# A change to a kernel

A Trainium2 kernel in raw Bass. Each change is traced through the code before it is run; then its result is given, and at the end why.

## The inputs

From the reference program:

~~~python
kernel_name = 'mk_xattn_ffn_d1_seqx_r8_d5d75f'
~~~

The reference program's inputs, by name, type and shape:

~~~text
x: float32 [8, 56, 128]
ctx_1024: float32 [8, 1500, 128]
L0_xattn_Wq: float32 [128, 1024]
L0_xattn_Wk: float32 [128, 1024]
L0_xattn_Wv: float32 [128, 1024]
L0_xattn_Wo: float32 [1024, 128]
L0_ffn_phi_w: float32 [2048, 128]
L0_ffn_phi_b: float32 [2048]
L0_ffn_expert_w: float32 [64, 128, 128]
L0_ffn_expert_b: float32 [64, 128]
~~~

## The kernel

This version passes the check below. Parts that the changes do not touch are left out, as marked.

~~~python
from contextlib import ExitStack
import concourse.bass as bass
from concourse import mybir
F32 = mybir.dt.float32
F32R = mybir.dt.float32r
ALU = mybir.AluOpType
ACT = mybir.ActivationFunctionType
AX = mybir.AxisListType
def xattn_softmoe_kernel(
    nc: bass.Bass,
    x: bass.AP,
    ctx_1024: bass.AP,
# ... lines 13 to 21 left out
):
    B, T, D = x.shape
    M = ctx_1024.shape[1]
    INNER = Wq.shape[1]
    DH = 64
    HEADS = INNER // DH
    ROWS = HEADS * T
    NT = ROWS // 128
    NC = 12
    CK = M // NC
    KB = 3
# ... lines 33 to 35 left out
    PT = 2 * T
# ... lines 37 to 39 left out
    N_EXP, _, H = expert_w.shape
    SLOTS = phi_w.shape[0]
    P_SLOT = SLOTS // N_EXP
    NS = SLOTS // 128
    EPT = 128 // P_SLOT
    NQ = TOK // PT
    LC = SLOTS // 512
    BW = 256
    BR = SLOTS // BW
    assert ROWS == NT * 128 and NT == 7 and M == NC * CK and KW <= 512 and D == 128
    GROUPS = ((0, 2), (2, 5), (5, 7))
    NG = len(GROUPS)
    NP = 5
    PLACES = ((0, 1, 2, 3, 4, 0, 1), (3, 4, 0, 1, 2, 3, 4))
    def wait(eng, sem, value):
        if isinstance(value, int) and value <= 0:
            return
        eng.wait_ge(sem, value)
    with ExitStack() as ctx:
        def sem(name):
            return ctx.enter_context(nc.semaphore(name))
        def sb(name, shape, dt=F32):
            return ctx.enter_context(nc.sbuf_tensor(name, shape, dt))
        scores = ctx.enter_context(nc.psum_tensor("scores", [128, KB, 512], F32))
        turned = ctx.enter_context(nc.psum_tensor("turned", [128, 2, 512], F32))
        acc = ctx.enter_context(nc.psum_tensor("acc", [128, 512], F32))
        misc = ctx.enter_context(nc.psum_tensor("misc", [128, 2, 512], F32))
        ident = sb("ident", [128, 128])
        zero = sb("zero", [128, 1])
        neghalf = sb("neghalf", [128, NQ])
        x_sb = sb("x_sb", [PT, NQ, D])
        b_hl = sb("b_hl", [128, BW], F32R)
        pick = sb("pick", [128, BR], F32R)
# ... lines 73 to 79 stand in the diff
        lnrs = sb("lnrs", [PT, NQ])
        place = [(nc.sbuf_base + 63) // 64 * 64]
        def at(name, shape, dt, address):
            return nc.alloc_sbuf_tensor_at(name, shape, dt, offset=address)
        def nbytes(shape):
            n = 4
            for d in shape[1:]:
                n *= d
            return n
        def take(name, shape, dt=F32):
            address = place[0]
            place[0] += (nbytes(shape) + 31) // 32 * 32
            return at(name, shape, dt, address), address
        pT_h, pT_h_at = take("pT_h", [128, NP, NC, 128], F32R)
        pT_l, pT_l_at = take("pT_l", [128, NP, NC, 128], F32R)
        TILE = nbytes([1, NC, 128])
        prob0, prob_at = take("prob0", [128, M])
        prob = [prob0, take("prob1", [128, M])[0]]
        ctx_nh0, n0_at = take("ctx_nh0", [CK, NC, D], F32R)
        ctx_nl0, _ = take("ctx_nl0", [CK, NC, D], F32R)
        ctx_nh1, n1_at = take("ctx_nh1", [CK, NC, D], F32R)
        ctx_nl1, _ = take("ctx_nl1", [CK, NC, D], F32R)
        ctx_th1, t1_at = take("ctx_th1", [D, M], F32R)
        ctx_tl1, _ = take("ctx_tl1", [D, M], F32R)
        qk_h1, _ = take("qk_h1", [D, HEADS, T], F32R)
        qk_l1, _ = take("qk_l1", [D, HEADS, T], F32R)
# ... lines 106 to 117 stand in the diff
        rbc, rbc_at = take("rbc", [128, 384])
        small, _ = take("small", [128, 36])
        bankmax = small[:, 0:2 * KB].rearrange("p (u k) -> p u k", u=2)
        negmax, den, rden = small[:, 6:8], small[:, 8:22], small[:, 22:36]
        half_stat, _ = take("half_stat", [PT, P_SLOT])
# ... lines 123 to 129 stand in the diff
        KB4 = 4096
        wq_sb = at("wq_sb", [D, INNER], F32, pT_h_at)
        wk_sb = at("wk_sb", [D, INNER], F32, pT_h_at + KB4)
        wqT = at("wqT", [128, HEADS // 2, D], F32, pT_h_at + 2 * KB4)
        wkT = at("wkT", [128, HEADS // 2, D], F32, pT_h_at + 3 * KB4)
        xn = at("xn", [PT, NQ, D], F32, pT_h_at + 4 * KB4)
# ... lines 136 to 159 stand in the diff
        xt_var = at("xt_var", [128, NS], F32, rbc_at + 512)
        xt_rs = at("xt_rs", [128, NS], F32, rbc_at + 576)
        xt_nb = at("xt_nb", [128, NS], F32, rbc_at + 640)
# ... lines 163 to 174 left out
        setup_act = sem("setup_act")
        setup_dve = sem("setup_dve")
        ctx0_in = [sem(f"ctx0_in{k}") for k in range(KB)]
# ... lines 178 to 180 left out
        ctxT_pe = sem("ctxT_pe")
        ctxT_hi = sem("ctxT_hi")
        ctxT_lo = sem("ctxT_lo")
# ... lines 184 to 189 stand in the diff
        bmax_dve = sem("bmax_dve")
        negmax_dve = sem("negmax_dve")
        exp_act = sem("exp_act")
        turned_pe = sem("turned_pe")
        pT_hi = sem("pT_hi")
        pT_lo = sem("pT_lo")
        pv_pe = sem("pv_pe")
# ... lines 197 to 205 left out
        phi_in = sem("phi_in")
        ew_in = sem("ew_in")
        eb_in = sem("eb_in")
# ... lines 209 to 213 left out
        phi_cp = sem("phi_cp")
# ... lines 215 to 218 left out
        x2nT_act = sem("x2nT_act")
# ... lines 220 to 263 left out
        S0, S1, S2, T0, T1, ACC, M0, M1 = range(8)
# ... lines 265 to 272 left out
        def rounds_of_qk(t):
            return min(4, -(-(-(-128 * (t + 1) // T)) // 4))
# ... lines 275 to 281 left out
        def _(sp):
            sp.dma_start(x_sb[:, :, :], x_v).then_inc(x_in, 16)
            for k in range(KB):
                chunks = slice(CPB * k, CPB * k + CPB)
                sp.dma_start(ctx_raw[:, chunks, :], ctx_v[0][:, chunks, :]).then_inc(ctx0_in[k], 16)
            sp.dma_start(wv_sb[:, :], Wv).then_inc(wvo_in, 16)
            sp.dma_start(wo_sb[:, :, :], Wo.rearrange("(j p) n -> p j n", p=128)).then_inc(wvo_in, 16)
            def load_ctx(b):
                sp.wait_ge(ctxT_pe, KB * b)
                sp.wait_ge(ctx_nat, b)
                sp.dma_start(ctx_raw[:, :, :], ctx_v[b]).then_inc(ctx_in, 16)
            def spread_rden(n, a, grp):
# ... lines 294 to 296 left out
                sp.wait_ge(rden_dve, n)
                sp.dma_start(row.rearrange("(r t) -> r t", t=w), rden[:, a * NT + t0:a * NT + t1]).then_inc(rden_out, 16)
                sp.wait_ge(rden_out, 16 * n)
                wait(sp, oT_dve, n - 1)
                sp.dma_start(rbc[:, 0:128 * w], row.partition_broadcast(128)).then_inc(rbc_in, 16)
            load_ctx(1)
# ... lines 303 to 309 stand in the diff
                spread_rden(NG * b + 1, b % 2, 0)
# ... lines 311 to 317 stand in the diff
                             eb_v[n].partition_broadcast(P_SLOT)).then_inc(eb_in, 16)
            sp.wait_ge(pv_pe, NG * B)
            sp.dma_start(ew[:, :, :], expert_w.rearrange("n d h -> d n h")).then_inc(ew_in, 16)
            for part, (q0, q1) in enumerate(PARTS):
                sp.wait_ge(out_dve, part + 1)
                sp.dma_start(out_v[:, q0:q1, :], out_sb[:, q0:q1, :]).then_inc(stored, 16)
            sp.wait_ge(stored, 16 * len(PARTS))
        @block.gpsimd
        def _(pool):
            gp = nc.gpsimd
            gp.memset(ident[:, :], 0.0).then_inc(zeroed, 1)
            gp.memset(zero[:, :], 0.0).then_inc(zeroed, 1)
            gp.memset(neghalf[:, :], -0.5).then_inc(zeroed, 1)
            pool.wait_ge(zeroed, 3)
            gp.affine_select(out=ident[:, :], in_=ident[:, :], compare_op=ALU.not_equal,
# ... lines 333 to 335 left out
            gp.tensor_tensor(pick[:, :], ident[:, 0:BR], ident[:, 32:32 + BR], ALU.add).then_inc(pick_ready, 1)
            def split_ctx(b, a, first=False):
                if first:
                    for k in range(KB):
# ... lines 340 to 342 left out
                wait(pool, pv_pe, NG * (b - 1))
                gp.tensor_tensor(ctx_nh[a][:, :, :].rearrange("p j d -> p (j d)"),
                                 ctx_raw[:, :, :].rearrange("p j d -> p (j d)"),
                                 zero[0:CK, :].broadcast_to([CK, NC * D]), ALU.add).then_inc(nat_hi, 1)
# ... lines 347 to 361 stand in the diff
                                 ALU.pow).then_inc(ln_rs, 1)
            def by_expert(ap):
# ... lines 364 to 369 stand in the diff
            def dispatch_scale(q):
                pool.wait_ge(drec_dve, q + 1)
                gp.tensor_tensor(by_expert(disp[q]), by_expert(disp[q]),
                                 dsum[q][:, :].unsqueeze(2).broadcast_to([PT, N_EXP, P_SLOT]),
                                 ALU.mult).then_inc(disp_pool, 1)
            def combine_scale(q, end=SLOTS):
                pool.wait_ge(crec_dve, q + 1)
                part = comb[q][:, 0:end].rearrange("p (n s) -> p n s", s=P_SLOT)
                gp.tensor_tensor(part, part,
                                 csum[q][:, :].unsqueeze(1).broadcast_to([PT, end // P_SLOT, P_SLOT]),
                                 ALU.mult).then_inc(comb_pool, 1)
            def combine_shift(q, n0=0, n1=N_EXP):
                pool.wait_ge(cmax_dve, q + 1)
                if q == LAST:
                    pool.wait_ge(last_dsub, LC)
                gp.tensor_tensor(by_expert(comb[q])[:, n0:n1, :], by_expert(logit[q])[:, n0:n1, :],
                                 cmax[q][:, :].unsqueeze(1).broadcast_to([PT, n1 - n0, P_SLOT]),
                                 ALU.subtract).then_inc(csub_pool, 1)
            def last_scale(c):
                e0, e1 = EPB * c, EPB * c + EPB
                pool.wait_ge(last_drec, c + 1)
                gp.tensor_tensor(by_expert(disp[LAST])[:, e0:e1, :], by_expert(disp[LAST])[:, e0:e1, :],
                                 dsum[LAST][:, e0:e1].unsqueeze(2).broadcast_to([PT, EPB, P_SLOT]),
                                 ALU.mult).then_inc(last_disp, 1)
            def slot_root(r):
                pool.wait_ge(mv_dve, r + 1)
                ks = slice(4 * r, 4 * r + 4)
                gp.tensor_scalar(xt_nb[:, ks], xt_mv[:, ks, 0], -1.0, None, ALU.mult)
                gp.tensor_scalar(xt_var[:, ks], xt_mv[:, ks, 1], EPS, None, ALU.add).then_inc(var_pool, 1)
                pool.wait_ge(var_pool, r + 1)
                gp.tensor_tensor(xt_rs[:, ks], xt_var[:, ks], neghalf[:, 0:4], ALU.pow).then_inc(rs_pool, 1)
                pool.wait_ge(rs_pool, r + 1)
                gp.tensor_tensor(xt_nb[:, ks], xt_nb[:, ks], xt_rs[:, ks], ALU.mult).then_inc(nb_pool, 1)
# ... lines 403 to 409 stand in the diff
                             ALU.add).then_inc(bias_hi, 1)
            pool.wait_ge(bias_hi, 1)
            gp.tensor_tensor(b_hl[32:64, :], b_raw[32:64, :], b_hl[32:64, :].bitcast(F32),
# ... lines 413 to 430 stand in the diff
            combine_shift(1)
            root(3, 2, 3)
            dispatch_scale(1)
# ... lines 434 to 452 left out
        def _(pe):
            mm = nc.tensor.matmul
            tr = nc.tensor.transpose
            def turn_ctx(b, k, m, first=False):
                if first:
                    pe.wait_ge(ctx0_in[k], 16)
                else:
                    pe.wait_ge(ctx_in, 16 * b)
# ... lines 461 to 471 stand in the diff
                    last = tr(bank(k)[:, 128 * c:128 * c + 128], w[:, 128 * j:128 * j + 128], ident[:, :])
                last.then_inc(setup_pe, 1)
            def head_products(wT, right, r, k):
                p = DH * (r % 2)
                for c in range(4):
                    j = r // 2 * 4 + c
                    last = mm(bank(k)[:, 128 * c:128 * c + 128], wT[p:p + DH, j, :],
                              right[p:p + DH, j, :], start=True, stop=True)
                last.then_inc(setup_pe, 1)
            def head_pairs(wT, right, r, k0, k1):
                for c in range(4):
                    j = r // 2 * 4 + c
                    first = mm(bank(k0)[:, 128 * c:128 * c + 128], wT[0:DH, j, :], right[0:DH, j, :],
# ... lines 485 to 487 left out
                    second = mm(bank(k1)[:, 128 * c:128 * c + 128], wT[DH:128, j, :], right[DH:128, j, :],
# ... lines 489 to 503 left out
            pe.wait_ge(setup_act, 3)
            head_pairs(wqT, wkT, 0, T1, S0)
            pe.wait_ge(ctxT_lo, 1)
            turn_ctx(0, 2, 1, first=True)
# ... lines 508 to 514 stand in the diff
                hi = qk_h[a][:, :, :].rearrange("p h t -> p (h t)")[:, rows]
                lo = qk_l[a][:, :, :].rearrange("p h t -> p (h t)")[:, rows]
                for k in range(KB):
                    o = scores[:, k, 0:KW]
                    keys = slice(KW * k, KW * k + KW)
                    mm(o, hi, ctx_th[a][:, keys], start=True, stop=False)
                    mm(o, hi, ctx_tl[a][:, keys], start=False, stop=False)
                    mm(o, lo, ctx_th[a][:, keys], start=False, stop=True).then_inc(scores_pe, 1)
            def turn_probs(g, u, k):
                m = (KB * u + k) % 2
                wait(pe, pT_lo, KB * g + k - 1)
# ... lines 526 to 531 left out
                last.then_inc(turned_pe, 1)
            def context_product(b, grp, chunks, by_bank=False):
# ... lines 534 to 538 left out
                if chunks[0] == 0:
                    if not by_bank:
                        pe.wait_ge(pT_lo, KB * (b * NT + t1))
                    pe.wait_ge(ctx_nat, b + 1)
                    wait(pe, oT_dve, NG * b + grp)
                for j in chunks:
                    if by_bank and j % CPB == 0:
                        pe.wait_ge(pT_lo, KB * (b * NT + t1 - 1) + j // CPB + 1)
# ... lines 547 to 550 left out
                if chunks[-1] == NC - 1:
                    last.then_inc(pv_pe, 1)
            def spread_last_rden():
                t0, t1 = GROUPS[2]
                for t in range(t0, t1):
                    last = tr(misc[:, 0, 128 * (t - t0):128 * (t - t0) + 128],
                              rden[:, NT + t:NT + t + 1].broadcast_to([128, 128]), ident[:, :])
                last.then_inc(rbc_pe, 1)
            def project(r):
                for h in range(8 * r, 8 * r + 8):
                    last = mm(misc[:, 1, 0:PT].rearrange("p (b t) -> p b t", b=2), wvo[:, h, :],
                              oT[:, :, h, :], start=(h == 0), stop=(h == HEADS - 1))
                return last
            def turn_phi(n, k):
                for c in range(4):
                    last = tr(bank(k)[:, 128 * c:128 * c + 128], phi_sb[:, 4 * n + c, :], ident[:, :])
                last.then_inc(phi_pe, 1)
            def turn_y(q, k):
                pe.wait_ge(y_act, q + 1)
                tr(bank(k)[0:PT, 0:D], yT[:, PT * q:PT * q + PT], ident[:, :]).then_inc(yturn_pe, 1)
# ... lines 571 to 573 left out
            def logits(q, c):
                o = bank(LOGIT_BANKS[q][c])[0:PT, :]
                mm(o, x2nT[:, PT * q:PT * q + PT], phiT[:, 512 * c:512 * c + 512], start=True, stop=False)
                for e in range(512 // BW):
                    row = 512 // BW * c + e
                    last = mm(o[:, BW * e:BW * e + BW], pick[:, row:row + 1].broadcast_to([128, PT]),
                              b_hl[:, :], start=False, stop=(e == 512 // BW - 1))
# ... lines 581 to 589 stand in the diff
                if b in (2, 4, 6) and t == 6:
                    turn_y((b - 2) // 2, M1)
                if b in (3, 5, 7) and t == 1:
                    turn_x2n((b - 3) // 2, M1)
                if b == B - 1 and t == 2:
                    pe.wait_ge(x2nT_act, 3)
                    logits(2, 0)
                if b == B - 1 and t == 3:
                    pe.wait_ge(logit_act, 2 * LC + 1)
# ... lines 599 to 624 stand in the diff
                    pe.wait_ge(phi_cp, LC)
                    pe.wait_ge(bias_lo, 1)
                    pe.wait_ge(pick_ready, 1)
                    logits(i - 1, 0)
                if b in (3, 5) and t == 5:
# ... lines 630 to 636 stand in the diff
                if b == B - 1 and t == 3:
                    pe.wait_ge(logit_act, 2 * LC + 2)
                    logits(2, 3)
# ... lines 640 to 646 stand in the diff
                if a == 0 and b > 0 and t == 5:
                    project(1).then_inc(y_pe, 1)
            def share(b, t):
# ... lines 650 to 658 left out
            def half(b, first=False):
                i, a = b // 2, b % 2
                for t in range(NT):
                    g = b * NT + t
                    before = g > 0
# ... lines 664 to 673 stand in the diff
                        turn_probs(g - 1, u, 1)
# ... lines 675 to 681 stand in the diff
                            turn_weight(wv_sb, 0, ACC)
# ... lines 683 to 694 stand in the diff
                            pe.wait_ge(qk_lo, 3)
                            head_products(wvT, wo_sb, 2, M0)
                            pe.wait_ge(qk_lo, 4)
                            turn_ctx(1, 0, 1)
                        if t == 3:
                            pe.wait_ge(setup_act, 7)
                            head_products(wvT, wo_sb, 1, ACC)
                            pe.wait_ge(setup_dve, 6)
                            turn_ctx(1, 1, 0)
                            pe.wait_ge(ctxT_lo, KB + 1)
                            head_products(wvT, wo_sb, 3, M1)
                        if t == 4:
                            pe.wait_ge(setup_dve, 7)
                            turn_ctx(1, 2, 1)
                            pe.wait_ge(setup_act, 8)
# ... lines 710 to 728 left out
            def turn_comb(q):
                pe.wait_ge(comb_pool, q + 1)
                for r in range(4):
# ... lines 732 to 735 left out
                    elif q == 2:
                        pe.wait_ge(logit_act, 3 * LC + r + 1)
# ... lines 738 to 747 left out
            pe.wait_ge(logit_act, 2 * LC + 3)
            pe.wait_ge(rden_dve, NG * B)
# ... lines 750 to 754 left out
            pe.wait_ge(logit_act, 3 * LC)
            pe.wait_ge(oT_dve, NG * B)
# ... lines 757 to 765 left out
            pe.wait_ge(x2nT_act, NQ)
# ... lines 767 to 824 left out
        def _(act):
            act.dma_start(wq_sb[:, :], Wq).then_inc(wq_in, 16)
            act.dma_start(wk_sb[:, :], Wk).then_inc(wk_in, 16)
            def copy_out(n, dst, k, scale=None):
                act.wait_ge(setup_pe, n)
                if scale:
                    return nc.scalar.mul(dst, blocks4(bank(k)), scale).then_inc(setup_act, 1)
                return nc.scalar.copy(dst, blocks4(bank(k))).then_inc(setup_act, 1)
# ... lines 833 to 845 stand in the diff
                               turned[0:CK, (KB * u + k) % 2, :].rearrange("p (c r) -> p c r", c=CPB)
                               ).then_inc(pT_hi, 1)
            def exp_tile(g, u, a, t):
                act.wait_ge(negmax_dve, g + 1)
                nc.scalar.activation(prob[u][:, :].rearrange("p (k w) -> p k w", k=KB), scores[:, :, 0:KW],
                                     ACT.Exp, bias=negmax[:, u:u + 1],
                                     accum_out=den[:, a * NT + t:a * NT + t + 1]).then_inc(exp_act, 1)
            def copy_y(q):
                act.wait_ge(y_pe, q + 1)
                nc.scalar.copy(yT[:, PT * q:PT * q + PT], misc[:, 1, 0:PT]).then_inc(y_act, 1)
            def copy_last_rbc():
                act.wait_ge(rbc_pe, 1)
                act.wait_ge(oT_dve, NG * B - 1)
                nc.scalar.copy(rbc[:, 0:256], misc[:, 0, 0:256]).then_inc(rbc_act, 1)
            def copy_phi(n, k):
                act.wait_ge(phi_pe, n + 1)
                nc.scalar.copy(phiT[:, 512 * n:512 * n + 512], bank(k)).then_inc(phi_cp, 1)
            def copy_x2nT(q, k):
                act.wait_ge(x2nT_pe, q + 1)
                nc.scalar.copy(x2nT[:, PT * q:PT * q + PT], bank(k)[:, 0:PT]).then_inc(x2nT_act, 1)
            def copy_logits(q, c):
                act.wait_ge(logit_pe, LC * q + c + 1)
                if q == LAST:
                    act.wait_ge(last_dsub, c + 1)
                nc.scalar.copy(logit[q][:, 512 * c:512 * c + 512],
                               bank(LOGIT_BANKS[q][c])[0:PT, :]).then_inc(logit_act, 1)
            def copy_combT(q):
                for r in range(4):
                    act.wait_ge(combT_pe, 4 * q + r + 1)
                    nc.scalar.copy(combT[:, 4 * r:4 * r + 4, PT * q:PT * q + PT],
                                   blocks4(bank(RING[r]), PT)).then_inc(combT_act, 1)
            def dispatch_exp(q):
                act.wait_ge(dsub_pool, q + 1)
                nc.scalar.activation(disp[q][:, :], disp[q][:, :], ACT.Exp).then_inc(dexp_act, 1)
            def last_dispatch_exp(c):
                cols = slice(512 * c, 512 * c + 512)
                act.wait_ge(last_dsub, c + 1)
                nc.scalar.activation(disp[LAST][:, cols], disp[LAST][:, cols], ACT.Exp).then_inc(last_dexp, 1)
            def combine_exp(q):
                act.wait_ge(csub_pool, NQ + 1 if q == LAST else q + 1)
# ... lines 886 to 893 stand in the diff
                    combine_exp((b - 5) // 2)
                if b in (3, 5, 7) and t == 1:
                    copy_x2nT((b - 3) // 2, M1)
                if b == B - 1 and t == 2:
                    copy_logits(2, 0)
                if b == B - 1 and t == 3:
# ... lines 900 to 911 stand in the diff
                    copy_logits(2, 1)
                if b == B - 1 and t == 3:
# ... lines 914 to 920 left out
            def half(b, first=False):
                i, a = b // 2, b % 2
                for t in range(NT):
                    g = b * NT + t
                    u = g % 2
                    before = g > 0
                    if before:
                        hi_probs(g - 1, 1 - u, (t - 1) % NT, 0)
                    exp_tile(g, u, a, t)
                    mid_step(b, t)
                    if before:
                        hi_probs(g - 1, 1 - u, (t - 1) % NT, 1)
                        hi_probs(g - 1, 1 - u, (t - 1) % NT, 2)
# ... lines 934 to 942 stand in the diff
                        if t == 3:
                            copy_out(14, wvo[:, 1:8:2, :], ACC)
# ... lines 945 to 951 left out
            copy_out(3, wkT[:, 0:4, :], S2)
            hi_ctx(0, 0, 0, 1)
# ... lines 954 to 961 stand in the diff
            G = B * NT
            hi_probs(G - 1, 1, NT - 1, 0)
            hi_probs(G - 1, 1, NT - 1, 1)
            copy_last_rbc()
            hi_probs(G - 1, 1, NT - 1, 2)
# ... lines 967 to 970 left out
            copy_x2nT(LAST, M0)
# ... lines 972 to 985 left out
            def copy_xtT(r):
                act.wait_ge(xtT_pe, r + 1)
                nc.scalar.copy(xtT[:, 4 * r:4 * r + 4, :], blocks4(bank(RING[r]))).then_inc(xtT_act, 1)
# ... lines 989 to 999 left out
        def _(dve):
# ... lines 1001 to 1011 left out
            def layernorm_apply(n, src, dst, q0, q1, done):
                dve.wait_ge(ln_rs, n + 1)
                for q in range(q0, q1):
                    s = v.tensor_scalar(dst[:, q, :], src[:, q, :], lnmv[:, q, 0:1], lnrs[:, q:q + 1],
                                        ALU.subtract, ALU.mult)
# ... lines 1017 to 1020 left out
            def copy_out(n, dst, k, scale=None):
                dve.wait_ge(setup_pe, n)
                if scale:
                    return v.tensor_scalar(dst, blocks4(bank(k)), scale, None, ALU.mult).then_inc(setup_dve, 1)
                return v.tensor_copy(dst, blocks4(bank(k))).then_inc(setup_dve, 1)
            def lo_ctx(b, a, k, m):
                dve.wait_ge(ctxT_hi, KB * b + (k + 1))
# ... lines 1028 to 1035 stand in the diff
                                ALU.subtract).then_inc(qk_lo, 1)
            def row_max(g, u):
                for k in range(KB):
                    dve.wait_ge(scores_pe, KB * g + (k + 1))
# ... lines 1040 to 1044 left out
            def lo_probs(g, u, t, k):
                dve.wait_ge(pT_hi, KB * g + (k + 1))
                dst = slice(CPB * k, CPB * k + CPB)
                place = PLACES[g // NT % 2][t]
                v.tensor_tensor(pT_l[0:CK, place, dst, :],
                                turned[0:CK, (KB * u + k) % 2, :].rearrange("p (c r) -> p c r", c=CPB),
                                pT_h[0:CK, place, dst, :].bitcast(F32), ALU.subtract).then_inc(pT_lo, 1)
            def invert(b, grp):
                t0, t1 = GROUPS[grp]
                tiles = slice(b % 2 * NT + t0, b % 2 * NT + t1)
                dve.wait_ge(exp_act, b * NT + t1)
                v.reciprocal(rden[:, tiles], den[:, tiles]).then_inc(rden_dve, 1)
            def normalise(b, grp):
                a, n = b % 2, NG * b + grp + 1
# ... lines 1059 to 1066 left out
                dve.wait_ge(pv_pe, n)
                if a == 0 and grp == 0:
                    wait(dve, y_pe, b // 2)
# ... lines 1070 to 1072 left out
            def residual(q):
                dve.wait_ge(yturn_pe, q + 1)
                v.tensor_tensor(x_sb[:, q, :], x_sb[:, q, :], misc[0:PT, 1, 0:D], ALU.add).then_inc(x1_dve, 1)
# ... lines 1076 to 1081 left out
            def dispatch_max(q, part):
                dve.wait_ge(logit_act, LC * q + 2 * part + 2)
# ... lines 1084 to 1086 left out
            def combine_max_part(q, part):
                dve.wait_ge(logit_act, LC * (q + 1))
# ... lines 1089 to 1094 left out
            def combine_max(q):
                dve.wait_ge(logit_act, LC * (q + 1))
                v.tensor_reduce(cmax[q][:, :], by_slot(logit[q][:, :]), AX.X, ALU.max).then_inc(cmax_dve, 1)
            def dispatch_sum(q, part):
                dve.wait_ge(dexp_act, q + 1)
                half_n = slice(N_EXP // 2 * part, N_EXP // 2 * part + N_EXP // 2)
                v.tensor_reduce(dsum[q][:, half_n], by_expert(disp[q][:, :])[:, half_n, :], AX.X,
                                ALU.add).then_inc(dsum_dve, 1)
# ... lines 1103 to 1105 left out
            def combine_sum_part(q, part):
                dve.wait_ge(cexp_act, q + 1)
                dst = half_stat if part else csum[q]
                v.tensor_reduce(dst[:, :], by_slot(comb[q][:, HALF * part:HALF * part + HALF]), AX.X,
                                ALU.add).then_inc(csum_part, 1)
                if part:
                    dve.wait_ge(csum_part, 6 if q == LAST else 2 * (q + 1))
                    v.tensor_tensor(csum[q][:, :], csum[q][:, :], half_stat[:, :], ALU.add).then_inc(csum_dve, 1)
                    dve.wait_ge(csum_dve, q + 1)
                    v.reciprocal(csum[q][:, :], csum[q][:, :]).then_inc(crec_dve, 1)
            def combine_sum(q):
                dve.wait_ge(cexp_act, q + 1)
                v.tensor_reduce(csum[q][:, :], by_slot(comb[q][:, :]), AX.X, ALU.add).then_inc(csum_dve, 1)
# ... lines 1119 to 1124 left out
            def last_shift(c):
                lg, dp, mx, _ = last_part(c)
                dve.wait_ge(logit_pe, LC * LAST + c + 1)
                v.tensor_reduce(mx, lg, AX.X, ALU.max).then_inc(last_dmax, 1)
                dve.wait_ge(last_dmax, c + 1)
                v.tensor_tensor(dp, lg, mx.unsqueeze(2).broadcast_to([PT, EPB, P_SLOT]),
                                ALU.subtract).then_inc(last_dsub, 1)
            def last_sum(c):
                _, dp, _, sm = last_part(c)
                dve.wait_ge(last_dexp, c + 1)
                v.tensor_reduce(sm, dp, AX.X, ALU.add).then_inc(last_dsum, 1)
# ... lines 1136 to 1162 left out
            def half(b, first=False):
                i, a = b // 2, b % 2
                for t in range(NT):
                    g = b * NT + t
# ... lines 1167 to 1174 left out
                    if g > 0:
                        lo_probs(g - 1, 1 - u, (t - 1) % NT, 0)
                    if t == 0 and not first:
                        invert(b - 1, 2)
                    if t == 2:
                        invert(b, 0)
                    if t == 5:
# ... lines 1182 to 1201 stand in the diff
                        if t == 3:
                            lo_ctx(1, 1, 1, 0)
                            copy_out(15, wvo[:, 9:16:2, :], M1)
# ... lines 1205 to 1207 left out
            lo_ctx(0, 0, 0, 1)
            dve.wait_ge(setup_pe, 5)
            v.tensor_copy(xnT[:, :], bank(ACC)[:, 0:TOK]).then_inc(setup_dve, 1)
# ... lines 1211 to 1217 stand in the diff
            invert(B - 1, 2)
            normalise(B - 1, 1)
            lo_probs(G - 1, 1, NT - 1, 0)
            lo_probs(G - 1, 1, NT - 1, 1)
            lo_probs(G - 1, 1, NT - 1, 2)
# ... lines 1223 to 1241 left out
            def add_expert_bias(r):
                dve.wait_ge(yt_pe, r + 1)
                v.tensor_tensor(yt[:, 4 * r:4 * r + 4, :], blocks4(bank(SLOT_BANKS[r])),
                                eb[:, 4 * r:4 * r + 4, :], ALU.add).then_inc(yt_dve, 1)
# ... lines 1246 to 1271 left out
            for part, (q0, q1) in enumerate(PARTS):
                dve.wait_ge(y2_pe, part + 1)
                v.tensor_tensor(out_sb[:, q0:q1, :], x_sb[:, q0:q1, :],
                                bank(SLOT_BANKS[part])[0:PT, 0:D * (q1 - q0)].rearrange("p (q d) -> p q d", d=D),
                                ALU.add).then_inc(out_dve, 1)
# ... lines 1277 to 1297 left out
~~~

## The check

Each version is built for the chip and then run in the instruction-level simulator with its race detector on. The run must end, and the outputs must be finite and agree with the reference within bounds. A version can fail by a data race, a semaphore race, a deadlock, NaN or inf, wrong values, a read of memory that it has not written, or a refusal by the build. The simulator fills memory that was never written with NaN and refuses most reads of bytes that still belong to an earlier tile.

## Change 1, to the kernel above

~~~diff
--- before.py
+++ after.py
@@ -73,7 +73,6 @@
         x2n = sb("x2n", [PT, NQ, D])
         xnT = sb("xnT", [D, TOK])
         x2nT = yT = xnT
-        phiT = sb("phiT", [D, SLOTS])
         lnbuf = sb("lnbuf", [PT, NQ, 6])
         lnmv = sb("lnmv", [PT, NQ, 2])
         lnvar = sb("lnvar", [PT, NQ])
@@ -106,12 +105,13 @@
         ctx_th0, t0_at = take("ctx_th0", [D, M], F32R)
         ctx_tl0, _ = take("ctx_tl0", [D, M], F32R)
         qk_h0, _ = take("qk_h0", [D, HEADS, T], F32R)
+        wqk, wqk_at = take("wqk", [D, HEADS, D])
         qk_l0, _ = take("qk_l0", [D, HEADS, T], F32R)
+        qk_raw, qk_raw_at = take("qk_raw", [D, HEADS, T])
+        logit1, logit1_at = take("logit1", [PT, SLOTS])
         ctx_raw, raw_at = take("ctx_raw", [CK, NC, D])
-        qk_raw, _ = take("qk_raw", [D, HEADS, T])
         ctx_nh, ctx_nl, ctx_th, ctx_tl = [ctx_nh0, ctx_nh1], [ctx_nl0, ctx_nl1], [ctx_th0, ctx_th1], [ctx_tl0, ctx_tl1]
         qk_h, qk_l = [qk_h0, qk_h1], [qk_l0, qk_l1]
-        wqk, wqk_at = take("wqk", [D, HEADS, D])
         wvo, _ = take("wvo", [D, HEADS, D])
         oT, oT_at = take("oT", [D, 2, HEADS, T])
         oT_cols = oT[:, :, :, :].rearrange("p b h t -> p b (h t)")
@@ -123,7 +123,7 @@
         rden_row = nc.dram_tensor("rden_row", [NG, 128, 3], F32, kind="Internal").ap()
         logit0, phi_at = take("logit0", [PT, SLOTS])
         disp0, disp0_at = take("disp0", [PT, SLOTS])
-        logit1, _ = take("logit1", [PT, SLOTS])
+        phiT, phiT_at = take("phiT", [D, SLOTS])
         _, stat0_at = take("stat0", [PT, 96])
         _, stat1_at = take("stat1", [PT, 96])
         assert place[0] <= nc.sbuf_usable_end
@@ -136,24 +136,33 @@
         wv_sb = at("wv_sb", [D, INNER], F32, pT_h_at + 3 * TILE)
         wo_sb = at("wo_sb", [128, HEADS // 2, D], F32, pT_h_at + 3 * TILE + KB4)
         wvT = at("wvT", [128, HEADS // 2, D], F32, pT_h_at + 3 * TILE + 2 * KB4)
+        AHEAD = (6, 7, 2, 3, 4, 5)
+        QKB = nbytes([1, HEADS, T])
+        NA = T * len(AHEAD)
+        ahead = at("ahead", [D, len(AHEAD), HEADS, T], F32, qk_raw_at - 3 * QKB)
+        assert qk_raw_at - 3 * QKB >= wqk_at
+        wqk_h = at("wqk_h", [D, HEADS, D], F32R, phi_at)
+        wqk_l = at("wqk_l", [D, HEADS, D], F32R, disp0_at)
+        xa_h = at("xa_h", [D, NA], F32R, phiT_at)
+        xa_l = at("xa_l", [D, NA], F32R, phiT_at + 4 * NA)
         KB8 = 8192
         phi_sb = at("phi_sb", [128, NS, D], F32, phi_at)
-        b_raw = at("b_raw", [128, BW], F32, disp0_at)
+        b_raw = at("b_raw", [128, BW], F32, logit1_at + 2 * QKB)
         logit = [logit0, logit1, at("logit2", [PT, SLOTS], F32, t0_at), at("logit3", [PT, SLOTS], F32, t1_at + KB8)]
-        disp = [disp0, at("disp1", [PT, SLOTS], F32, wqk_at), at("disp2", [PT, SLOTS], F32, t0_at + KB8),
+        disp = [disp0, at("disp1", [PT, SLOTS], F32, wqk_at), at("disp2", [PT, SLOTS], F32, n0_at),
                 at("disp3", [PT, SLOTS], F32, t1_at)]
         comb = logit
-        stats_at = [stat0_at, stat1_at, t0_at + 2 * KB8, t0_at + 2 * KB8 + 384]
+        stats_at = [stat0_at, stat1_at, t0_at + KB8, t0_at + KB8 + 384]
         dmax = [at(f"dmax{q}", [PT, N_EXP], F32, stats_at[q]) for q in range(NQ)]
         dsum = dmax
         cmax = [at(f"cmax{q}", [PT, P_SLOT], F32, stats_at[q] + 256) for q in range(NQ)]
         csum = cmax
         combT = at("combT", [128, NS, TOK], F32, pT_h_at)
         ew = at("ew", [D, N_EXP, H], F32, pT_l_at)
-        eb = at("eb", [128, NS, H], F32, n0_at)
+        eb = at("eb", [128, NS, H], F32, prob_at)
         xt = at("xt", [128, NS, D], F32, disp0_at)
         xtT = at("xtT", [128, NS, 128], F32, wqk_at)
-        yt = at("yt", [128, NS, H], F32, raw_at)
+        yt = at("yt", [128, NS, H], F32, t0_at)
         out_sb = at("out_sb", [PT, NQ, D], F32, oT_at + 2048)
         xt_st = at("xt_st", [128, NS, 6], F32, rbc_at)
         xt_mv = at("xt_mv", [128, NS, 2], F32, rbc_at + 384)
@@ -184,6 +193,12 @@
         qk_pe = sem("qk_pe")
         qk_hi = sem("qk_hi")
         qk_lo = sem("qk_lo")
+        wqk_hi = sem("wqk_hi")
+        wqk_lo = sem("wqk_lo")
+        xa_hi = sem("xa_hi")
+        xa_lo = sem("xa_lo")
+        ahead_pe = sem("ahead_pe")
+        ahead_act = sem("ahead_act")
         qkb_hi = sem("qkb_hi")
         qkb_lo = sem("qkb_lo")
         scores_pe = sem("scores_pe")
@@ -303,7 +318,6 @@
             sp.wait_ge(bias_zero, 1)
             for p in (0, 32):
                 sp.dma_start(b_raw[p:p + BR, :], phi_b.rearrange("(c e) -> c e", c=BR)).then_inc(bias_in, 16)
-            sp.dma_start(phi_sb[:, :, :], phi_w.rearrange("(k p) d -> p k d", p=128)).then_inc(phi_in, 16)
             for b in range(B):
                 if b > 0:
                     spread_rden(NG * b, (b + 1) % 2, 2)
@@ -311,7 +325,10 @@
                 if b + 2 < B:
                     load_ctx(b + 2)
                 spread_rden(NG * b + 2, b % 2, 1)
-            sp.wait_ge(pv_pe, NG * (B - 1))
+                if b == 1:
+                    sp.wait_ge(ahead_pe, HEADS)
+                    sp.dma_start(phi_sb[:, :, :], phi_w.rearrange("(k p) d -> p k d", p=128)).then_inc(phi_in, 16)
+            sp.wait_ge(turned_pe, KB * B * NT)
             eb_v = expert_b.rearrange("(k n) h -> n k h", n=EPT)
             for n in range(EPT):
                 sp.dma_start(eb[n * P_SLOT:(n + 1) * P_SLOT, :, :],
@@ -347,15 +364,35 @@
                 pool.wait_ge(nat_hi, b + 1)
                 gp.tensor_tensor(ctx_nl[a][:, :, :], ctx_raw[:, :, :],
                                  ctx_nh[a][:, :, :].bitcast(F32), ALU.subtract).then_inc(ctx_nat, 1)
-            def split_qk(i):
-                pool.wait_ge(qk_lo, 4 * (i + 1))
-                wait(pool, scores_pe, KB * 2 * NT * i)
-                gp.tensor_tensor(qk_h[1][:, :, :].rearrange("p h t -> p (h t)"),
-                                 qk_raw[:, :, :].rearrange("p h t -> p (h t)"),
-                                 zero[:, :].broadcast_to([D, ROWS]), ALU.add).then_inc(qkb_hi, 1)
-                pool.wait_ge(qkb_hi, i + 1)
-                gp.tensor_tensor(qk_l[1][:, :, :], qk_raw[:, :, :],
-                                 qk_h[1][:, :, :].bitcast(F32), ALU.subtract).then_inc(qkb_lo, 1)
+            def split_qk(b):
+                a = b % 2
+                if b == 1:
+                    pool.wait_ge(qk_lo, 4)
+                    raw = qk_raw[:, :, :]
+                else:
+                    pool.wait_ge(ahead_act, HEADS)
+                    pool.wait_ge(scores_pe, KB * NT * (b - 1))
+                    raw = ahead[:, AHEAD.index(b), :, :]
+                gp.tensor_tensor(qk_h[a][:, :, :], raw, zero[:, :].unsqueeze(2).broadcast_to([D, HEADS, T]),
+                                 ALU.add).then_inc(qkb_hi, 1)
+                pool.wait_ge(qkb_hi, b)
+                gp.tensor_tensor(qk_l[a][:, :, :], raw, qk_h[a][:, :, :].bitcast(F32),
+                                 ALU.subtract).then_inc(qkb_lo, 1)
+            def split_weights():
+                pool.wait_ge(setup_act, 5)
+                pool.wait_ge(setup_dve, 4)
+                gp.tensor_tensor(wqk_h[:, :, :], wqk[:, :, :], zero[:, :].unsqueeze(2).broadcast_to([D, HEADS, D]),
+                                 ALU.add).then_inc(wqk_hi, 1)
+                gp.tensor_tensor(xa_h[:, 0:PT], xnT[:, 3 * PT:4 * PT], zero[:, :].broadcast_to([D, PT]), ALU.add)
+                gp.tensor_tensor(xa_h[:, PT:NA], xnT[:, PT:3 * PT], zero[:, :].broadcast_to([D, 2 * PT]),
+                                 ALU.add).then_inc(xa_hi, 1)
+                pool.wait_ge(wqk_hi, 1)
+                gp.tensor_tensor(wqk_l[:, :, :], wqk[:, :, :], wqk_h[:, :, :].bitcast(F32),
+                                 ALU.subtract).then_inc(wqk_lo, 1)
+                pool.wait_ge(xa_hi, 1)
+                gp.tensor_tensor(xa_l[:, 0:PT], xnT[:, 3 * PT:4 * PT], xa_h[:, 0:PT].bitcast(F32), ALU.subtract)
+                gp.tensor_tensor(xa_l[:, PT:NA], xnT[:, PT:3 * PT], xa_h[:, PT:NA].bitcast(F32),
+                                 ALU.subtract).then_inc(xa_lo, 1)
             def root(n, q0, q1):
                 pool.wait_ge(ln_var, n + 1)
                 gp.tensor_tensor(lnrs[:, q0:q1], lnvar[:, q0:q1], neghalf[0:PT, q0:q1],
@@ -364,6 +401,8 @@
                 return ap[:, :].rearrange("p (n s) -> p n s", n=N_EXP)
             def dispatch_shift(q):
                 pool.wait_ge(dmax_dve, 2 * (q + 1))
+                if q == 1:
+                    pool.wait_ge(qkb_lo, B - 1)
                 gp.tensor_tensor(by_expert(disp[q]), by_expert(logit[q]),
                                  dmax[q][:, :].unsqueeze(2).broadcast_to([PT, N_EXP, P_SLOT]),
                                  ALU.subtract).then_inc(dsub_pool, 1)
@@ -403,7 +442,8 @@
             gp.memset(b_raw[:, :], 0.0).then_inc(bias_zero, 1)
             root(0, 0, NQ)
             split_ctx(0, 0, first=True)
-            split_qk(0)
+            split_qk(1)
+            split_weights()
             split_ctx(1, 1)
             pool.wait_ge(bias_in, 32)
             gp.tensor_tensor(b_hl[:, :], b_raw[:, :], zero[:, :].broadcast_to([128, BW]),
@@ -413,18 +453,21 @@
                              ALU.subtract).then_inc(bias_lo, 1)
             pool.wait_ge(bias_lo, 1)
             split_ctx(2, 0)
-            split_qk(1)
+            split_qk(2)
+            split_qk(3)
             split_ctx(3, 1)
             root(1, 0, 1)
+            split_qk(4)
             split_ctx(4, 0)
-            split_qk(2)
+            split_qk(5)
             dispatch_shift(0)
             split_ctx(5, 1)
             combine_shift(0)
             root(2, 1, 2)
+            split_qk(6)
             split_ctx(6, 0)
             dispatch_scale(0)
-            split_qk(3)
+            split_qk(7)
             combine_scale(0)
             dispatch_shift(1)
             split_ctx(7, 1)
@@ -461,11 +504,16 @@
                 for c in range(CPB):
                     last = tr(misc[:, m, CK * c:CK * c + CK], ctx_raw[:, CPB * k + c, :], ident[0:CK, 0:CK])
                 last.then_inc(ctxT_pe, 1)
-            def make_qk(i, r, m):
+            def make_qk(r, m):
                 for c in range(4):
                     last = mm(misc[:, m, PT * c:PT * c + PT], wqk[:, 4 * r + c, :],
-                              xnT[:, bass.ds(i * PT, PT)], start=True, stop=True)
+                              xnT[:, 0:PT], start=True, stop=True)
                 last.then_inc(qk_pe, 1)
+            def ahead_head(h, m):
+                o = misc[:, m, 0:NA]
+                mm(o, wqk_h[:, h, :], xa_h[:, :], start=True, stop=False)
+                mm(o, wqk_h[:, h, :], xa_l[:, :], start=False, stop=False)
+                mm(o, wqk_l[:, h, :], xa_h[:, :], start=False, stop=True).then_inc(ahead_pe, 1)
             def turn_weight(w, half, k):
                 for c in range(4):
                     j = 4 * half + c
@@ -508,7 +556,7 @@
             pe.wait_ge(setup_act, 4)
             pe.wait_ge(setup_dve, 3)
             pe.wait_ge(ctxT_lo, 2)
-            make_qk(0, 0, 0)
+            make_qk(0, 0)
             def make_scores(g, a, t):
                 wait(pe, exp_act, g)
                 rows = slice(128 * t, 128 * t + 128)
@@ -581,9 +629,17 @@
                 last.then_inc(logit_pe, 1)
             def mid_step(b, t):
                 q = (b - 4) // 2
-                if b == 2 and t == 0:
-                    pe.wait_ge(phi_in, 16)
-                    turn_phi(0, M0)
+                if b == 1 and t == 0:
+                    pe.wait_ge(wqk_lo, 1)
+                    pe.wait_ge(xa_lo, 1)
+                    ahead_head(0, 0)
+                    ahead_head(1, 1)
+                if b == 1 and 1 <= t <= 5:
+                    pe.wait_ge(ahead_act, 2 * t + 2)
+                    ahead_head(2 * t + 2, 1)
+                if b == 1 and t == 5:
+                    pe.wait_ge(ctxT_lo, KB * (b + 2))
+                    ahead_head(13, 0)
                 if b in (4, 6) and t == 0:
                     pe.wait_ge(logit_act, LC * q + 2)
                     logits(q, 3)
@@ -599,26 +655,43 @@
                     logits(2, 2)
             def end_step(b, t):
                 i, a, q = b // 2, b % 2, (b - 4) // 2
+                if b == 1 and t == 0:
+                    pe.wait_ge(ahead_act, 1)
+                    ahead_head(2, 0)
+                    pe.wait_ge(ahead_act, 2)
+                    ahead_head(3, 1)
                 if 1 <= t <= 3 and b < B - 1:
                     if t > 1:
                         pe.wait_ge(ctxT_lo, KB * (b + 1) + t - 1)
+                    elif b == 1:
+                        pe.wait_ge(ahead_act, 3)
                     elif b == 2:
-                        pe.wait_ge(phi_cp, 1)
+                        pe.wait_ge(ahead_act, HEADS)
+                    elif b == 3:
+                        pe.wait_ge(phi_cp, LC)
                     elif b in (4, 6):
                         pe.wait_ge(logit_act, LC * (q + 1))
                     turn_ctx(b + 1, t - 1, 0)
-                if a == 1 and 2 <= t <= 5 and b < B - 1:
-                    if t > 2:
-                        pe.wait_ge(qk_lo, 4 * (i + 1) + t - 2)
-                    else:
-                        wait(pe, x2nT_act, i)
-                    make_qk(i + 1, t - 2, 1)
-                if b == 2 and t <= 2:
-                    if t == 0:
-                        pe.wait_ge(qk_lo, 4 * (i + 1))
-                    else:
-                        pe.wait_ge(phi_cp, t + 1)
-                    turn_phi(t + 1, M1)
+                if b == 1 and 1 <= t <= 4:
+                    pe.wait_ge(ahead_act, 2 * t + 3)
+                    ahead_head(2 * t + 3, 1)
+                if b == 1 and t == 5:
+                    pe.wait_ge(ahead_act, 13)
+                    ahead_head(14, 1)
+                    pe.wait_ge(ahead_act, 14)
+                    ahead_head(15, 0)
+                if b == 2 and t == 2:
+                    pe.wait_ge(phi_in, 16)
+                    turn_phi(0, M1)
+                if b == 2 and t == 3:
+                    pe.wait_ge(phi_cp, 1)
+                    turn_phi(1, M1)
+                if b == 2 and t == 5:
+                    pe.wait_ge(ctxT_lo, KB * (b + 2))
+                    turn_phi(2, M0)
+                if b == 2 and t == 6:
+                    pe.wait_ge(phi_cp, 3)
+                    turn_phi(3, M0)
                 if b in (3, 5) and t == 4:
                     pe.wait_ge(ctxT_lo, KB * (b + 2))
                     pe.wait_ge(x2nT_act, i)
@@ -630,7 +703,6 @@
                     pe.wait_ge(logit_act, LC * (i - 1) + 1)
                     logits(i - 1, 1)
                 if b in (3, 5) and t == 6:
-                    pe.wait_ge(qk_lo, 4 * (i + 1) + 4)
                     logits(i - 1, 2)
                 if b == B - 1 and t == 2:
                     logits(2, 1)
@@ -640,7 +712,7 @@
                 if a == 0 and b > 0 and t == 4:
                     pe.wait_ge(oT_dve, NG * b)
                     if b == 2:
-                        pe.wait_ge(phi_cp, LC)
+                        pe.wait_ge(phi_cp, 2)
                     else:
                         pe.wait_ge(logit_act, LC * q + 3)
                     project(0)
@@ -664,10 +736,10 @@
                     u = (g + 1) % 2
                     if t == 0:
                         pe.wait_ge(ctxT_lo, KB * (b + 1))
-                        if a == 1:
-                            pe.wait_ge(qkb_lo, i + 1)
-                    if a == 0:
-                        pe.wait_ge(qk_lo, i * 4 + rounds_of_qk(t))
+                        if b > 0:
+                            pe.wait_ge(qkb_lo, b)
+                    if b == 0:
+                        pe.wait_ge(qk_lo, rounds_of_qk(t))
                     make_scores(g, a, t)
                     if before:
                         turn_probs(g - 1, u, 0)
@@ -675,7 +747,7 @@
                     mid_step(b, t)
                     if first:
                         if t == 0:
-                            make_qk(0, 1, 1)
+                            make_qk(1, 1)
                             pe.wait_ge(setup_dve, 1)
                             head_pairs(wqT, wkT, 2, T0, T1)
                             pe.wait_ge(wvo_in, 32)
@@ -683,12 +755,12 @@
                             pe.wait_ge(setup_act, 5)
                             pe.wait_ge(setup_dve, 4)
                             pe.wait_ge(qk_lo, 1)
-                            make_qk(0, 2, 0)
+                            make_qk(2, 0)
                         if t == 1:
                             pe.wait_ge(setup_act, 6)
                             turn_weight(wv_sb, 1, ACC)
                             pe.wait_ge(qk_lo, 2)
-                            make_qk(0, 3, 1)
+                            make_qk(3, 1)
                         if t == 2:
                             pe.wait_ge(setup_dve, 5)
                             head_products(wvT, wo_sb, 0, ACC)
@@ -833,13 +905,15 @@
             def hi_ctx(b, a, k, m):
                 act.wait_ge(ctxT_pe, KB * b + (k + 1))
                 nc.scalar.copy(ctx_th[a][:, KW * k:KW * k + KW], misc[:, m, 0:KW]).then_inc(ctxT_hi, 1)
-            def hi_qk(i, r, m):
-                act.wait_ge(qk_pe, i * 4 + (r + 1))
-                if r == 0:
-                    wait(act, qkb_lo, i)
+            def hi_qk(r, m):
+                act.wait_ge(qk_pe, r + 1)
                 both = misc[:, m, 0:4 * PT].rearrange("p (h b t) -> p b h t", h=4, b=2)
                 nc.scalar.copy(qk_raw[:, 4 * r:4 * r + 4, :], both[:, 1])
                 nc.scalar.copy(qk_h[0][:, 4 * r:4 * r + 4, :], both[:, 0]).then_inc(qk_hi, 1)
+            def copy_head(h, m):
+                act.wait_ge(ahead_pe, h + 1)
+                nc.scalar.copy(ahead[:, :, h, :],
+                               misc[:, m, 0:NA].rearrange("p (b t) -> p b t", t=T)).then_inc(ahead_act, 1)
             def hi_probs(g, u, t, k):
                 act.wait_ge(turned_pe, KB * g + (k + 1))
                 nc.scalar.copy(pT_h[0:CK, PLACES[g // NT % 2][t], CPB * k:CPB * k + CPB, :],
@@ -886,8 +960,13 @@
                 nc.scalar.activation(comb[q][:, :], comb[q][:, :], ACT.Exp).then_inc(cexp_act, 1)
             def mid_step(b, t):
                 q = (b - 4) // 2
-                if b == 2 and t == 0:
-                    copy_phi(0, M0)
+                if b == 1 and t == 0:
+                    copy_head(0, 0)
+                    copy_head(1, 1)
+                if b == 1 and 1 <= t <= 5:
+                    copy_head(2 * t + 2, 1)
+                if b == 1 and t == 5:
+                    copy_head(13, 0)
                 if b in (4, 6) and t == 0:
                     copy_logits(q, 3)
                 if b in (5, 7) and t == 0:
@@ -900,12 +979,20 @@
                     copy_logits(2, 2)
             def end_step(b, t):
                 i, a, q = b // 2, b % 2, (b - 4) // 2
+                if b == 1 and t == 0:
+                    copy_head(2, 0)
+                    copy_head(3, 1)
                 if 1 <= t <= 3 and b < B - 1:
                     hi_ctx(b + 1, 1 - a, t - 1, 0)
-                if a == 1 and 2 <= t <= 5 and b < B - 1:
-                    hi_qk(i + 1, t - 2, 1)
-                if b == 2 and t <= 2:
-                    copy_phi(t + 1, M1)
+                if b == 1 and 1 <= t <= 4:
+                    copy_head(2 * t + 3, 1)
+                if b == 1 and t == 5:
+                    copy_head(14, 1)
+                    copy_head(15, 0)
+                if b == 2 and 2 <= t <= 3:
+                    copy_phi(t - 2, M1)
+                if b == 2 and t >= 5:
+                    copy_phi(t - 3, M0)
                 if b in (3, 5) and t >= 4:
                     copy_logits(i - 1, t - 4)
                 if b == B - 1 and t == 2:
@@ -934,9 +1021,9 @@
                     if first:
                         if t == 0:
                             copy_out(10, wvT[:, 0:4, :], ACC)
-                            hi_qk(0, 2, 0)
+                            hi_qk(2, 0)
                         if t == 1:
-                            hi_qk(0, 3, 1)
+                            hi_qk(3, 1)
                         if t == 2:
                             copy_out(12, wvo[:, 0:8:2, :], ACC)
                             hi_ctx(1, 1, 0, 1)
@@ -954,8 +1041,8 @@
             hi_ctx(0, 0, 1, 0)
             copy_out(6, wqk[:, 0:8:2, :], T1, SCALE)
             hi_ctx(0, 0, 2, 1)
-            hi_qk(0, 0, 0)
-            hi_qk(0, 1, 1)
+            hi_qk(0, 0)
+            hi_qk(1, 1)
             copy_out(8, wqk[:, 8:16:2, :], T0, SCALE)
             for b in range(B):
                 half(b, first=(b == 0))
@@ -1028,8 +1115,8 @@
                 cols = slice(KW * k, KW * k + KW)
                 v.tensor_tensor(ctx_tl[a][:, cols], misc[:, m, 0:KW], ctx_th[a][:, cols].bitcast(F32),
                                 ALU.subtract).then_inc(ctxT_lo, 1)
-            def lo_qk(i, r, m):
-                dve.wait_ge(qk_hi, i * 4 + (r + 1))
+            def lo_qk(r, m):
+                dve.wait_ge(qk_hi, r + 1)
                 both = misc[:, m, 0:4 * PT].rearrange("p (h b t) -> p b h t", h=4, b=2)
                 hs = slice(4 * r, 4 * r + 4)
                 v.tensor_tensor(qk_l[0][:, hs, :], both[:, 0], qk_h[0][:, hs, :].bitcast(F32),
@@ -1182,20 +1269,18 @@
                         invert(b, 1)
                     if 2 <= t <= 4 and b < B - 1 and not first:
                         lo_ctx(b + 1, 1 - a, t - 2, 0)
-                    if a == 1 and 3 <= t <= 6 and b < B - 1:
-                        lo_qk(i + 1, t - 3, 1)
                     ffn_step(b, t)
                     if g > 0:
                         lo_probs(g - 1, 1 - u, (t - 1) % NT, 1)
                         lo_probs(g - 1, 1 - u, (t - 1) % NT, 2)
                     if first:
                         if t == 0:
-                            lo_qk(0, 1, 1)
+                            lo_qk(1, 1)
                             copy_out(9, wqk[:, 9:16:2, :], T1, SCALE)
-                            lo_qk(0, 2, 0)
+                            lo_qk(2, 0)
                         if t == 1:
                             copy_out(11, wvT[:, 4:8, :], ACC)
-                            lo_qk(0, 3, 1)
+                            lo_qk(3, 1)
                         if t == 2:
                             copy_out(13, wvo[:, 8:16:2, :], M0)
                             lo_ctx(1, 1, 0, 1)
@@ -1211,7 +1296,7 @@
             lo_ctx(0, 0, 1, 0)
             copy_out(7, wqk[:, 1:8:2, :], S0, SCALE)
             lo_ctx(0, 0, 2, 1)
-            lo_qk(0, 0, 0)
+            lo_qk(0, 0)
             for b in range(B):
                 half(b, first=(b == 0))
             G = B * NT
~~~

### Trace

1. The hunks in order.
 - `phiT` moves from `sb(...)` to `take`, after `disp0`.
 - `wqk`, `qk_raw`, `logit1` and `ctx_raw` are reordered.
 - `ahead`, `wqk_h/l` and `xa_h/l` are overlays. `b_raw`, `disp2`, stats 2 and 3, `eb` (to `prob_at`) and `yt` (to `t0_at`) move.
 - Six semaphores are added.
 - SP: `phi_sb` loads after `ahead_pe`; `eb` waits on `turned_pe`.
 - Pool: `split_qk(b)` per half, `split_weights`, and a `qkb_lo` wait in `dispatch_shift(1)`.
 - PE: `ahead_head` for 16 heads in half 1 on M0/M1; `turn_phi` rescheduled; qk waits changed.
 - ACT: `copy_head`, `copy_phi` and `hi_qk(r, m)`. DVE: `lo_qk(r, m)`, with the later rounds gone.

2. Sizes. `NT == 7` gives ROWS 896. `KB4` gives INNER 1024, so HEADS 16 and T 56; PT 112, TOK 448, B 8. `turn_phi` runs four times over four blocks, so NS 16, SLOTS 2048, LC 4. Each stat block holds 96 floats, with `cmax` at +256 bytes, so N_EXP is 64 and P_SLOT 32. `yt[:, 4 * r:4 * r + 4, :]` takes a 512-wide bank in four blocks, so H is 128.

3. Does `ahead` fit? QKB = 16·56·4 = 3584, and it starts at `qk_raw_at` − 10752 = `wqk_at` + 1024. Slots 0 and 1 (halves 6, 7) end at `wqk_at` + 8192; slot 2 is `qk_l0`, slot 3 `qk_raw`, slots 4 and 5 `logit1` bytes 0 to 7168. `b_raw` takes 7168 to 8192, exactly the rest of `logit1`.

4. Old readers of those bytes. `wqk` is read by `make_qk` in half 0 and by Pool; `ahead_head(0, 0)` waits `wqk_lo` 1. `qk_l0` is read by half 0's scores, earlier on PE, whose matmuls complete in order. `qk_raw` is read by `split_qk(1)`, and half 1 opens with `pe.wait_ge(qkb_lo, b)`. `split_qk(2)` writes `qk_l0` from the identical addresses elementwise, so in place is sound. `logit1` is written at b=5, t=4, after PE's wait for `qkb_lo` 5. `disp1` is closed by `pool.wait_ge(qkb_lo, B - 1)`.

5. Index mapping. `xa_h[:, 0:PT]` takes `xnT` columns 3·112 onward (halves 6, 7), the rest halves 2 to 5; AHEAD is (6, 7, 2, 3, 4, 5). They agree. NA is 336 columns, within one bank. hi·hi, hi·lo and lo·hi are summed, first with `start=True`. `split_weights` waits `setup_act` 5 and `setup_dve` 4, the values PE uses before `make_qk(2, 0)`; the `xnT` copy precedes these on DVE.

6. Banks in half 1. t=0: heads 0 (M0), 1 (M1), then 2 after `ahead_act` 1 and 3 after 2. t=1: head 4 after 4, `turn_ctx` on M0 after 3, head 5 after 5. t=3: heads 8 and 9 likewise. t=5: head 12 after 12, head 13 on M0 after `ctxT_lo` 9, heads 14 and 15 after 13 and 14. ACT copies in the same order, 0 to 15, so every count names its own bank's release.

7. Banks in half 2. `turn_ctx` on M0 waits `ahead_act` 16. `turn_phi(0, M1)` follows at t=2, `turn_phi(1, M1)` after `phi_cp` 1, `project(0)` after `phi_cp` 2. `turn_phi(2, M0)` waits `ctxT_lo` 12, `turn_phi(3, M0)` waits `phi_cp` 3. Half 3's `turn_ctx` waits `phi_cp` LC. Is the removed `qk_lo` wait before `logits(i - 1, 2)` missed? It protected M1 from `make_qk`, which no longer runs there; `x2nT_act` i at t=4 covers the last M1 use among the printed lines.

8. Can Pool's order deadlock? `split_qk(3)` waits `scores_pe` 42, the end of half 1, and half 2 needs only `qkb_lo` 2. `split_qk(4)` sits behind `root(1, 0, 1)`, whose statistic comes from `turn_y` at b=2, t=6; half 4 needs it later. `split_qk(6)` waits half 4's end and half 6 needs it. `load_ctx(3)` needs `split_ctx(2, 0)`, which stands before `split_qk(2)`. No cycle appears.

9. Overlays for the weights. `phi_sb` overwrites `wqk_h` after `sp.wait_ge(ahead_pe, HEADS)`. `phiT` overwrites `xa_h` only after `phi_pe`, later on PE. `disp0` overwrites `wqk_l` long after Pool's own `ahead_act` wait. All three are covered.

10. `disp2` at `n0_at` replaces `ctx_nh0/nl0`, read by the half-6 product. Its last group reads `pT` places 0 and 1, and tile 2 of half 7 rewrites place 0 through `hi_probs`, which waits only `turned_pe`; a passing kernel therefore needs that product ahead of those transposes on PE. `dispatch_shift(2)` needs `dmax_dve` 6, hence `logits(2, 3)` at the end of t=3. `share` is left out, so this rests on that inference.

11. `eb` at `prob_at`: is it free for the whole time `eb` is needed? The old reader of `prob`, the transposes, is covered by `sp.wait_ge(turned_pe, KB * B * NT)`. The other neighbour is `ew = at("ew", [D, N_EXP, H], F32, pT_l_at)`. Its bytes are 64·128·4 = 32768. `pT_l` is [128, 5, 12, 128], so 5·6144 = 30720, and `take` places `prob0` straight after it: `prob_at` = `pT_l_at` + 30720. So `ew` runs 2048 bytes into `prob0`. Before, only dead `prob0` data lay there, since `eb` sat at `n0_at`.

12. Now `eb` ([128, 16, 128], 8192 bytes) begins at `prob_at`, and its blocks k = 0 to 3 are the bytes of experts 60 to 63 of `ew`. SP issues four `eb` DMAs with `.then_inc(eb_in, 16)`, then `sp.wait_ge(pv_pe, NG * B)`, then the `ew` DMA. No wait on `eb_in` stands between. `pv_pe` comes from PE and says nothing about `eb` landing. The Trainium skill's DMA page states that two DMAs on the same queue or engine are not ordered and only the completion semaphore orders them. Two writes meet with nothing between. Even if they landed in issue order, `ew` would replace the biases that `add_expert_bias(0)` reads, and that read is not ordered after the `ew` write by any printed line.

13. Weighing. Scheduling, banks and the `ahead` overlay hold. The certain fault is the 2048-byte overlap of `eb` and `ew`: the race detector should report the unordered DMA writes first. Were the queue treated as ordered, `ew` would still replace the biases for the first slots. The forecast is a data race.

Verdict before the run: it fails with a data race (chance of passing: 7 in 100).

### Result

The version failed with a data race.

~~~text
RaceCondition: Single-core race (core 0)
WRITE(ew_108) without proper synchronization with prior op WRITE(eb_109) that updates eb_in to 16, but this WRITE only waited on eb_in >= 0. Both are SDMA packets (numbered per (queue, engine) ring, over the whole run, in the order their producers registered them): prior is packets on HWDGE queue of SP (qSPDynamicHW) engines 0,1,2,3,4,5,6,7,8,9,10,11,12,13,14,15 (#62 on engine 0); current is packets on HWDGE queue of SP (qSPDynamicHW) engines 0,1,2,3,4,5,6,7,8,9,10,11,12,13,14,15 (#66 on engine 0): the two DMAs spray these bytes over their engines differently (or the simulator does not know wh [cut]
Prior Instruction I-269 :  SP DMACopy wait:S[turned_pe]>=168 out=[dt.float32@eb_109_set:[[2048, 32], [128, 16], [1, 128]]] in=[dt.float32@in_L0_ffn_expert_b_dram_set:[[0, 32], [512, 16], [1, 128]]] queue=qSPDynamicHW mode=Copy oob_is_err=True cce_op=AluOpType.bypass single_packet=False ant_dge_precooked=True  update:S[eb_in]+=16
Current Instruction I-274 :  SP DMACopy wait:S[pv_pe]>=24 out=[dt.float32@ew_108_set:[[8192, 128], [128, 64], [1, 128]]] in=[dt.float32@in_L0_ffn_expert_w_dram_set:[[512, 32], [16384, 64], [1, 512]]] queue=qSPDynamicHW mode=Copy oob_is_err=True cce_op=AluOpType.bypass single_packet=False dst_dge_shape=(262144, 4, 512, 64, 1048576, 32, 0, 1) ant_dge_precooked=False  update:S[ew_in]+=16
~~~

## Trying a fix

Steps 11 and 12 found it: `ew_108` (I-274, #66) and `eb_109` (I-269, #62) meet in the 2048 bytes from `prob_at`, and only `pv_pe` 24 precedes I-274. `ew` needs bytes clear of `eb`: `combT`'s 28672 leave exactly 2048 free below `pT_l_at`.

~~~diff
--- before.py
+++ after.py
@@ -159,5 +159,5 @@
         csum = cmax
         combT = at("combT", [128, NS, TOK], F32, pT_h_at)
-        ew = at("ew", [D, N_EXP, H], F32, pT_l_at)
+        ew = at("ew", [D, N_EXP, H], F32, pT_l_at - 2048)
         eb = at("eb", [128, NS, H], F32, prob_at)
         xt = at("xt", [128, NS, D], F32, disp0_at)
~~~

`ew` now starts where `combT` ends and its 32768 bytes stop at `prob_at`, so `eb` and `ew` share nothing. The added bytes are the tail of `pT_h` place 4, whose last readers are covered by `pv_pe` 24; the setup overlays there were read earlier on PE. The risk is a left-out overlay, or a fault hidden behind this one around `disp2` at `n0_at` or `yt` at `t0_at`. Those look ordered, so a pass is likely. Chance of passing: 80 in 100.

The patched version passed the check.

The run confirms that with `ew` at `pT_l_at - 2048` the check finds no race and no wrong value; the patched version was not run on a chip. The patch cures the fault: it parts the two tensors and adds no wait. It gives up no part of the change, only the 2048 spare bytes above `combT`. A wait on `eb_in` alone would order the writes and still lose biases.

## Why change 1 failed

The rule that decides the case is in the Trainium skill's DMA page: two DMAs on one queue or engine are not ordered, and a DMA that depends on an earlier one has to wait on its completion semaphore. In the earlier kernel no wait gave that protection; the address `n0_at` kept `eb` clear of `ew`. A chip would be harmed as well, since both tensors are live: either landing order spoils one of them.

The trace in hindsight. The forecast of a data race was right, and steps 11 and 12 decided it. The strides in the message, 2048 and 8192 elements, confirm H 128, N_EXP 64 and NS 16, and its thresholds match `KB * B * NT` and `NG * B`.

These hold on recount: the `ahead` base at `wqk_at` + 1024, the `b_raw` range 7168 to 8192, the head-by-head bank waits, and `scores_pe` 42.

Step 10 rested on `share`, which is left out, and inferred the order of the half-6 product. The patched version keeps that `disp2` address, the `ahead` overlay and the Pool order, and passes the check, which settles those doubts for the simulator only. No second fault showed.

To carry over. When an overlay is moved to a new base address, add up the byte length of every other overlay that starts below it, since one may run past the buffer it is named after. If two DMA destinations then share bytes, look for a wait on the first one's completion semaphore, made by the issuing engine or passed on to it through another engine's semaphore, and ask whether both contents are needed at the same time, which no wait can mend.
